# A change to a kernel

A Trainium2 kernel in Tile for eight cores. Each change is traced through the code before it is run; then its result is given, and at the end why.

## The inputs

From the reference program:

~~~python
kernel_name = 'mk_decoder_preln_d1_seqx_r4_a5c9f9'
~~~

The reference program's inputs, by name, type and shape, before any split over the cores:

~~~text
x: bfloat16 [16, 256, 256]
ctx_1024: bfloat16 [16, 256, 256]
L0_attn_w_qkv: bfloat16 [256, 768]
L0_attn_w_out: bfloat16 [256, 256]
L0_attn_b_out: bfloat16 [256]
L0_xattn_ln_media_w: bfloat16 [256]
L0_xattn_ln_media_b: bfloat16 [256]
L0_xattn_ln_lat_w: bfloat16 [256]
L0_xattn_ln_lat_b: bfloat16 [256]
L0_xattn_Wq: bfloat16 [256, 512]
L0_xattn_Wk: bfloat16 [256, 512]
L0_xattn_Wv: bfloat16 [256, 512]
L0_xattn_Wout: bfloat16 [512, 256]
L0_ffn_Wm: bfloat16 [256, 256]
L0_ffn_bm: bfloat16 [256]
L0_ffn_expert_emb: bfloat16 [32, 16]
L0_ffn_W1: bfloat16 [16, 32, 128]
L0_ffn_b1: bfloat16 [16, 128]
L0_ffn_W2: bfloat16 [16, 128, 32]
L0_ffn_b2: bfloat16 [16, 32]
L0_ffn_Wo: bfloat16 [256, 256]
L0_ffn_bo: bfloat16 [256]
~~~

## The kernel

This version passes the check below.

~~~python
import contextlib
import itertools
import numpy as np
from concourse import bass, mybir
from concourse.kernels.custom_comms.operand import DstId, remote_transfer
from concourse.libnrt import (
    TRN2_NUM_CORES_PER_NODE as NODE,
    PhysicalAddress,
    get_dma_mask_from_physical,
    logical_to_physical_core_id,
)
BF = mybir.dt.bfloat16
F32 = mybir.dt.float32
ALU = mybir.AluOpType
ACTF = mybir.ActivationFunctionType
AX = mybir.AxisListType
EPS = 1e-5
RMAX = 1.0e18
RMIN = 1.0e-18
def input_shard_spec():
    sh = (("core_a", "core_b", "hbm"), None, None)
    return {"x": sh, "ctx_1024": sh}
def _const_arrays():
    eye = np.ascontiguousarray((np.eye(128, dtype=np.float32).view(np.uint32) >> 16).astype(np.uint16))
    theta = (1.0 / 10000.0 ** (np.arange(0, 16, 2, dtype=np.float32) / np.float32(16))).astype(np.float32)
    ang = np.outer(np.concatenate([np.arange(j, 256, 2) for j in range(2)]).astype(np.float32), theta)
    d = np.arange(128) % 16
    cf = np.zeros((128, 82), np.float32)
    cf[:, 0:64] = eye.view(np.float32)
    cf[:, 64:80] = -1e-6 * np.arange(16)
    for y in range(2):
        cf[:, 80 + y] = np.arange(128) // 16 % 2 == y
    rt = np.zeros((128, 2, 256), np.float32)
    rt[:, 0] = np.cos(ang).T[d % 8]
    rt[:, 1] = np.sin(ang).T[d % 8] * np.where(d < 8, -1.0, 1.0)[:, None]
    return cf, rt
def kernel(tc, ins, outs):
    nc = tc.nc
    cf_a, rt_a = _const_arrays()
    cf_d = nc.inline_tensor(cf_a, name="cftab")
    rt_d = nc.inline_tensor(rt_a, name="rttab")
    with contextlib.ExitStack() as es:
        pool = lambda n, b, **k: es.enter_context(tc.tile_pool(name=n, bufs=b, **k))
        cp = pool("const", 1)
        wp = pool("work", 2)
        rp = pool("res", 2)
        big = pool("big", 2, space=bass.MemoryType.PSUM)
        mmp = pool("mm", 2, space=bass.MemoryType.PSUM)
        def ps(g, shape, dt=F32):
            t = mmp.tile([128, 512], F32, name=f"mm{g}", tag=f"mm{g}")
            ap = t[:]
            if dt == BF:
                ap = ap.bitcast(BF)
            n = int(np.prod(shape[1:]))
            ap = ap[:, 0:n]
            if len(shape) == 3:
                ap = ap.rearrange("p (a b) -> p a b", a=shape[1])
            elif len(shape) == 4:
                ap = ap.rearrange("p (a b c) -> p a b c", a=shape[1], b=shape[2])
            return ap
        def bg():
            return big.tile([128, 2, 512], F32, name="bgt", tag="bgt")
        def mm(out, l, r, start=True, stop=True):
            nc.tensor.matmul(out, l, r, start=start, stop=stop)
        def wload(name, src, shape, q=None):
            t = cp.tile(shape, BF, name=name)
            (q or nc.sync).dma_start(out=t[:], in_=src)
            return t
        cf = cp.tile([128, 82], F32, name="cf")
        rt = cp.tile([128, 2, 256], F32, name="rt")
        x_sb = [wload("x0", ins["x"][0].rearrange("(p j) d -> p j d", j=2), [128, 2, 256])]
        nc.scalar.dma_start(out=cf[:], in_=cf_d[:])
        wqkv = cp.tile([128, 2, 768], BF, name="wqkv")
        for a, e in ((0, 512), (512, 768)):
            nc.scalar.dma_start(out=wqkv[:, :, a:e], in_=ins["L0_attn_w_qkv"].rearrange("(c p) n -> p c n", p=128)[:, :, a:e])
        x_sb.append(wload("x1i", ins["x"][1].rearrange("(p j) d -> p j d", j=2), [128, 2, 256]))
        nc.sync.dma_start(out=rt[:], in_=rt_d[:])
        c_sb = [wload(f"c{b}", ins["ctx_1024"][b].rearrange("(p j) d -> p j d", j=2), [128, 2, 256]) for b in range(2)]
        ident = cf[:, 0:64].bitcast(BF)
        nhalf = cp.tile([128, 2], F32, name="nhalf")
        nc.gpsimd.memset(nhalf[:], -0.5)
        warm = cp.tile([128, 2], F32, name="warm")
        nc.scalar.activation(warm[:], nhalf[:], ACTF.Exp)
        zero = cp.tile([128, 512], BF, name="zero")
        nc.vector.memset(zero[:].bitcast(F32), 0.0)
        vec = cp.tile([128, 128], BF, name="vec")
        nc.gpsimd.memset(vec[:].bitcast(F32), 0.0)
        wout = wload("wout", ins["L0_attn_w_out"].rearrange("(c p) n -> p c n", p=128), [128, 2, 256], nc.scalar)
        bout = wload("bout", ins["L0_attn_b_out"][:].unsqueeze(0), [1, 256], nc.scalar)
        for i, n in enumerate(["L0_xattn_ln_media_w", "L0_xattn_ln_media_b", "L0_xattn_ln_lat_w", "L0_xattn_ln_lat_b", "L0_ffn_bm"]):
            nc.sync.dma_start(out=vec[2 * i:2 * i + 2, :], in_=ins[n].rearrange("(c p) -> c p", p=128))
        nc.sync.dma_start(out=vec[10:26, :], in_=ins["L0_ffn_b1"][:, :])
        wk = wload("wk", ins["L0_xattn_Wk"].rearrange("(c p) n -> p c n", p=128), [128, 2, 512])
        wv = wload("wv", ins["L0_xattn_Wv"].rearrange("(c p) n -> p c n", p=128), [128, 2, 512])
        wq = wload("wq", ins["L0_xattn_Wq"].rearrange("(c p) n -> p c n", p=128), [128, 2, 512])
        wo2 = wload("wo2", ins["L0_xattn_Wout"].rearrange("(c p) n -> p c n", p=128), [128, 4, 256])
        wm = wload("wm", ins["L0_ffn_Wm"].rearrange("(c p) n -> p c n", p=128), [128, 2, 256])
        w1 = cp.tile([128, 16, 128], BF, name="w1")
        w2 = cp.tile([128, 16, 32], BF, name="w2")
        embD = cp.tile([128, 64], BF, name="embD")
        b2bd = cp.tile([128, 256], BF, name="b2bd")
        def load_ffn():
            nc.gpsimd.memset(embD[:].bitcast(F32), 0.0)
            nc.gpsimd.memset(b2bd[:].bitcast(F32), 0.0)
            for a in range(4):
                nc.sync.dma_start(out=embD[32 * a:32 * a + 32, 16 * a:16 * a + 16], in_=ins["L0_ffn_expert_emb"][:, :])
            for a in range(4):
                nc.sync.dma_start(out=w1[32 * a:32 * a + 32], in_=ins["L0_ffn_W1"].rearrange("e d i -> d e i"))
            nc.sync.dma_start(out=w2[:], in_=ins["L0_ffn_W2"].rearrange("e i o -> i e o"))
            for h in range(8):
                nc.sync.dma_start(out=b2bd[16 * h:16 * h + 16, 32 * h:32 * h + 32], in_=ins["L0_ffn_b2"][:, :])
            for v in va_:
                nc.gpsimd.memset(v[:, :, :, 16:17], 1.0)
            for v in xv_:
                nc.gpsimd.memset(v[:, :, :, 64:65], 1.0)
            nc.gpsimd.memset(ones[:], 1.0)
            nc.gpsimd.memset(ones_r[:], 1.0)
        wo = cp.tile([128, 2, 256], BF, name="wo")
        bo = cp.tile([1, 256], BF, name="bo")
        va_ = [cp.tile([128, 2, 16, 17], BF, name=f"va{b}") for b in range(2)]
        xv_ = [cp.tile([128, 4, 8, 65], BF, name=f"xv{b}") for b in range(2)]
        RC = cp.tile([128, 2, 2, 24], F32, name="RC")
        ones = cp.tile([128, 1], BF, name="ones")
        ones_r = cp.tile([1, 128], BF, name="ones_r")
        vecT = cp.tile([128, 26], F32, name="vecT")
        b2T = cp.tile([128, 2, 128], BF, name="b2T")
        b2wo = cp.tile([128, 256], BF, name="b2wo")
        wr = cp.tile([128, 2, 512], BF, name="wr")
        for i in range(2):
            nc.scalar.copy(wr[:].rearrange("p c (h y d) -> p c h y d", y=2, d=8)[:, :, :, i, :], wqkv[:, :, 0:512].rearrange("p c (h y d) -> p c h y d", y=2, d=8)[:, :, :, 1 - i, :])
        def setup_x():
            pv = ps(0, [128, 128], BF)
            nc.tensor.transpose(pv, vec[:], ident)
            nc.vector.tensor_copy(vecT[:], pv[:, 0:26])
        def setup_ffn():
            nc.sync.dma_start(out=wo[:], in_=ins["L0_ffn_Wo"].rearrange("(c p) n -> p c n", p=128))
            nc.sync.dma_start(out=bo[:], in_=ins["L0_ffn_bo"][:].unsqueeze(0))
            pb = ps(1, [128, 2, 128], BF)
            for c in range(2):
                nc.tensor.transpose(pb[:, c], b2bd[:, 128 * c:128 * c + 128], ident)
            nc.vector.tensor_copy(b2T[:], pb)
            pw = ps(1, [128, 256])
            for c in range(2):
                mm(pw, b2T[:, c], wo[:, c, :], c == 0, c == 1)
            nc.vector.tensor_copy(b2wo[:], pw)
        def warm_up(n):
            t = ps(1, [128, 512])
            for _ in range(n):
                mm(t, zero[:, 0:128], zero[:])
        def stats(src, j, mv):
            st = wp.tile([128, 6], F32, name="st", tag="st", bufs=4)
            nc.vector.bn_stats(st[:], src)
            nc.vector.bn_aggr(mv[:, j, :], st[:])
        def ln_factor(mv, tag, double=False):
            ve = wp.tile([128, 2], F32, name="ve", tag="ve" + tag)
            nc.vector.tensor_scalar(ve[:], mv[:, :, 1], 1.0 + EPS if double else 1.0, EPS * EPS if double else EPS, op0=ALU.mult, op1=ALU.add)
            rs = wp.tile([128, 2], F32, name="rs", tag="rs" + tag)
            nc.gpsimd.tensor_tensor(rs[:], ve[:], nhalf[:, 0:2], op=ALU.pow)
            return mv, rs
        def ln_stats(src, tag):
            mv = wp.tile([128, 2, 2], F32, name="mv", tag="mv" + tag)
            for j in range(2):
                stats(src[:, j, :], j, mv)
            return ln_factor(mv, tag)
        def ln_apply(b, src, st):
            mv, rs = st
            xn = wp.tile([128, 2, 256], BF, name="xn", tag="xn")
            for j in range(2):
                nc.vector.tensor_scalar(xn[:, j, :], src[:, j, :], mv[:, j, 0:1], rs[:, j:j + 1], op0=ALU.subtract, op1=ALU.mult)
            pt = ps(b, [128, 2, 256], BF)
            for c in range(2):
                for j in range(2):
                    nc.tensor.transpose(pt[:, c, 128 * j:128 * j + 128], xn[:, j, 128 * c:128 * c + 128], ident)
            return pt
        def run(*gens):
            for g in gens:
                for _ in g:
                    pass
        S = [dict() for _ in range(2)]
        def attn_norm(b):
            pt = ln_apply(b, x_sb[b][:], S[b]["st"])
            xnT = wp.tile([128, 2, 256], BF, name="xnT", tag="xnT")
            nc.scalar.copy(xnT[:], pt)
            S[b].update(xnT=xnT, qk=cp.tile([128, 2, 2, 256], BF, name=f"qk{b}"), qT=cp.tile([128, 2, 2, 256], BF, name=f"qT{b}"))
        def attn_qk(b, c2):
            xnT = S[b]["xnT"]
            if (b, c2) == (0, 0):
                t = bg()
                parts = [(slice(0, 2), t[:])]
                outs_ = [t[:, i] for i in range(2)]
            else:
                parts = [(slice(i, i + 1), ps(b, [128, 1, 512])) for i in range(2)]
                outs_ = [p[1][:, 0] for p in parts]
            for i, t in enumerate(outs_):
                o = 256 * i + 128 * c2
                for c in range(2):
                    mm(t[:, 0:256], wqkv[:, c, o:o + 128], xnT[:, c, :], c == 0, c == 1)
                for c in range(2):
                    mm(t[:, 256:512], wr[:, c, o:o + 128], xnT[:, c, :], c == 0, c == 1)
            S[b]["qkp", c2] = parts
        def attn_rope(b, c2):
            qk, qT = S[b]["qk"], S[b]["qT"]
            t1 = wp.tile([128, 2, 256], BF, name="t1", tag="t1")
            t2 = wp.tile([128, 2, 256], BF, name="t2", tag="t2")
            for sl, t in S[b]["qkp", c2]:
                n = sl.stop - sl.start
                nc.vector.tensor_tensor(t1[:, sl], t[:, :, 0:256], rt[:, 0].unsqueeze(1).to_broadcast([128, n, 256]), op=ALU.mult)
                nc.vector.tensor_tensor(t2[:, sl], t[:, :, 256:512], rt[:, 1].unsqueeze(1).to_broadcast([128, n, 256]), op=ALU.mult)
            nc.vector.tensor_tensor(qk[:, c2], t1[:], t2[:], op=ALU.add)
            for y in range(2):
                nc.vector.tensor_scalar(qT[:, c2, y], qk[:, c2, 0], cf[:, 80 + y:81 + y], None, op0=ALU.mult)
        def attn_v(b):
            xnT = S[b]["xnT"]
            pvv = ps(b, [128, 2, 256])
            for j in range(2):
                for c in range(2):
                    mm(pvv[:, j], xnT[:, c, 128 * j:128 * j + 128], wqkv[:, c, 512:768], c == 0, c == 1)
            nc.vector.tensor_copy(va_[b][:, :, :, 0:16], pvv.rearrange("p j (h d) -> p j h d", d=16))
        def new_P():
            return wp.tile([128, 8192], BF, name="P", tag="P")
        def attn_scores(b):
            P = S[b]["P"] = new_P()
            qT, kT = S[b]["qT"], S[b]["qk"]
            for c in range(2):
                for r2 in range(2):
                    for kt in range(2):
                        t = bg()
                        for ri in range(2):
                            r = 2 * r2 + ri
                            mm(t[:, ri, :], kT[32 * r:32 * r + 32, c, 1, 128 * kt:128 * kt + 128], qT[32 * r:32 * r + 32, c].rearrange("p y t -> p (y t)"))
                        o = 4096 * kt + 2048 * c + 1024 * r2
                        nc.scalar.activation(P[:, o:o + 1024], t[:].rearrange("p r q -> p (r q)"), ACTF.Exp, scale=0.25)
                        yield
        def safe_block(b, s_ps, n, scale, dsts):
            nm = wp.tile([128, 1], F32, name="snm", tag="snm")
            nc.vector.tensor_reduce(nm[:], s_ps, axis=AX.X, op=ALU.max, negate=True)
            nc.vector.tensor_scalar(nm[:], nm[:], scale, None, op0=ALU.mult)
            e = wp.tile([128, 512], BF, name="sex", tag="sex", bufs=1)
            nc.scalar.activation(e[:, 0:n], s_ps, ACTF.Exp, bias=nm[:], scale=scale)
            pt = ps(b, [128, n], BF)
            for k in range(n // 128):
                nc.tensor.transpose(pt[:, 128 * k:128 * k + 128], e[:, 128 * k:128 * k + 128], ident)
            nc.vector.tensor_copy(dsts, pt.rearrange("p (k q) -> p k q", q=128))
        def attn_scores_safe(b):
            P = S[b]["P"] = new_P()
            qT, kT = S[b]["qT"], S[b]["qk"]
            Pv = P[:].rearrange("p (k h q) -> p k h q", k=2, h=16)
            for j in range(2):
                for h in range(16):
                    c, r, y = h // 8, (h // 2) % 4, h % 2
                    sp = ps(b, [128, 256])
                    mm(sp, qT[32 * r:32 * r + 32, c, y, 128 * j:128 * j + 128], kT[32 * r:32 * r + 32, c, 1, :])
                    safe_block(b, sp, 256, 0.25, Pv[:, :, h, 128 * j:128 * j + 128])
        def attn_out(b):
            s = S[b]
            va = va_[b]
            Pv = s["P"][:].rearrange("p (k h q) -> p k h q", k=2, h=16)
            x1 = s["x1"] = rp.tile([128, 2, 256], F32, name="x1", tag="x1")
            os_, oTs = [], []
            for j in range(2):
                po = ps(b, [128, 16, 17])
                for c in range(2):
                    for h in range(8 * c, 8 * c + 8):
                        for kt in range(2):
                            mm(po[:, h, :], Pv[:, kt, h, 128 * j:128 * j + 128], va[:, kt, h, :], kt == 0, kt == 1)
                    if c == 0:
                        yield
                rc = RC[:, b, j, 0:16]
                nc.vector.reciprocal(rc, po[:, :, 16])
                o = wp.tile([128, 16, 16], BF, name="o", tag="o", bufs=4)
                nc.vector.tensor_tensor(o[:], po[:, :, 0:16], rc.unsqueeze(2).to_broadcast([128, 16, 16]), op=ALU.mult)
                os_.append(o)
                yield
            for j in range(2):
                pt2 = ps(b, [128, 2, 128], BF)
                for c in range(2):
                    nc.tensor.transpose(pt2[:, c, :], os_[j][:].rearrange("p h d -> p (h d)")[:, 128 * c:128 * c + 128], ident)
                oT = wp.tile([128, 2, 128], BF, name="oT", tag="oT")
                nc.vector.tensor_copy(oT[:], pt2)
                oTs.append(oT)
                yield
            mv = s["zmv"] = wp.tile([128, 2, 2], F32, name="mv", tag="mvz")
            for j in range(2):
                py = ps(b, [128, 256])
                mm(py, ones_r[:], bout[:], True, False)
                for c in range(2):
                    mm(py, oTs[j][:, c, :], wout[:, c, :], False, c == 1)
                nc.vector.tensor_tensor(x1[:, j, :], py, x_sb[b][:, j, :], op=ALU.add)
                stats(x1[:, j, :], j, mv)
                yield
        def x_ctx(b):
            s = S[b]
            s["cst"] = ln_stats(c_sb[b][:], "c")
            kv = wp.tile([128, 2, 512], BF, name="kv", tag="kv")
            xk = wp.tile([128, 4, 512], BF, name="xk", tag="xk")
            s.update(kv=kv, xk=xk, xv=xv_[b])
            yield
            pt = ln_apply(b, c_sb[b][:], s["cst"])
            yield
            for c in range(2):
                nc.vector.tensor_scalar(kv[:, c, 0:256], pt[:, c, :], vecT[:, 0 + c:1 + c], vecT[:, 2 + c:3 + c], op0=ALU.mult, op1=ALU.add)
            yield
            for m2 in range(2):
                x_k(b, 0, m2)
                yield
            yield from x_v(b, 0)
        def x_k(b, half, m2):
            kv, xk = S[b]["kv"], S[b]["xk"]
            pk = ps(b, [128, 2, 256])
            for mi in range(2):
                m = 2 * m2 + mi
                for c in range(2):
                    mm(pk[:, mi, :], wk[:, c, 128 * m:128 * m + 128], kv[:, c, 256 * half:256 * half + 256], c == 0, c == 1)
            nc.vector.tensor_copy(xk[:, 2 * m2:2 * m2 + 2, 256 * half:256 * half + 256], pk)
        def x_v(b, half):
            kv, xv = S[b]["kv"], S[b]["xv"]
            for k2 in range(2):
                kt = 2 * half + k2
                pvv = ps(b, [128, 512])
                for c in range(2):
                    mm(pvv, kv[:, c, 128 * kt:128 * kt + 128], wv[:, c, :], c == 0, c == 1)
                nc.vector.tensor_copy(xv[:, kt, :, 0:64], pvv.rearrange("p (h d) -> p h d", d=64))
                yield
        def x_norm(b):
            s = S[b]
            st = ln_factor(s["zmv"], "z", True)
            yield
            pt = ln_apply(b, s["x1"][:], st)
            yield
            for c in range(2):
                nc.vector.tensor_scalar(s["kv"][:, c, 256:512], pt[:, c, :], vecT[:, 4 + c:5 + c], vecT[:, 6 + c:7 + c], op0=ALU.mult, op1=ALU.add)
            s["xq"] = wp.tile([128, 4, 256], BF, name="xq", tag="xq")
            yield
        def x_q(b, m2):
            kv, xq = S[b]["kv"], S[b]["xq"]
            pk = ps(b, [128, 2, 256])
            for mi in range(2):
                m = 2 * m2 + mi
                for c in range(2):
                    mm(pk[:, mi, :], wq[:, c, 128 * m:128 * m + 128], kv[:, c, 256:512], c == 0, c == 1)
            (nc.vector.tensor_copy if m2 else nc.scalar.copy)(xq[:, 2 * m2:2 * m2 + 2, :], pk)
        def x_scores(b, k2, m2):
            s = S[b]
            xk, xq = s["xk"], s["xq"]
            Pv = s["P"][:].rearrange("p (h k q) -> p h k q", h=8, k=4)
            for c in (2 * m2, 2 * m2 + 1):
                t = bg()
                for ki in range(2):
                    kt = 2 * k2 + ki
                    for r in range(2):
                        mm(t[:, r, 256 * ki:256 * ki + 256], xk[64 * r:64 * r + 64, c, 128 * kt:128 * kt + 128], xq[64 * r:64 * r + 64, c, :])
                nc.scalar.activation(Pv[:, 2 * c:2 * c + 2, 2 * k2:2 * k2 + 2, :].rearrange("p r k q -> p r (k q)"), t[:], ACTF.Exp, scale=0.125)
                yield
        def x_scores_safe(b):
            s = S[b]
            xk, xq = s["xk"], s["xq"]
            Pv = s["P"][:].rearrange("p (h k q) -> p h k q", h=8, k=4)
            for j in range(2):
                for h in range(8):
                    rows = slice(64 * (h % 2), 64 * (h % 2) + 64)
                    sp = ps(b, [128, 512])
                    mm(sp, xq[rows, h // 2, 128 * j:128 * j + 128], xk[rows, h // 2, :])
                    safe_block(b, sp, 512, 0.125, Pv[:, h, :, 128 * j:128 * j + 128])
        def x_out(b):
            s = S[b]
            xv, x1 = s["xv"], s["x1"]
            Pv = s["P"][:].rearrange("p (h k q) -> p h k q", h=8, k=4)
            x2 = s["x2"]
            o2 = [wp.tile([128, 8, 64], BF, name="xo", tag="xo", bufs=4) for _ in range(2)]
            for hh in range(2):
                for j in range(2):
                    po = ps(b, [128, 4, 65])
                    for h4 in range(4):
                        h = 4 * hh + h4
                        for kt in range(4):
                            mm(po[:, h4, :], Pv[:, h, kt, 128 * j:128 * j + 128], xv[:, kt, h, :], kt == 0, kt == 3)
                        if h4 == 1:
                            yield
                    rc = RC[:, b, j, 16 + 4 * hh:20 + 4 * hh]
                    nc.vector.reciprocal(rc, po[:, :, 64])
                    nc.vector.tensor_tensor(o2[j][:, 4 * hh:4 * hh + 4, :], po[:, :, 0:64], rc.unsqueeze(2).to_broadcast([128, 4, 64]), op=ALU.mult)
                    yield
            oTs = []
            for j in range(2):
                pt2 = ps(b, [128, 4, 128], BF)
                for c in range(4):
                    nc.tensor.transpose(pt2[:, c, :], o2[j][:].rearrange("p h d -> p (h d)")[:, 128 * c:128 * c + 128], ident)
                oT = wp.tile([128, 4, 128], BF, name="xoT", tag="xoT")
                nc.vector.tensor_copy(oT[:], pt2)
                oTs.append(oT)
                yield
            mv = s["fmv"] = wp.tile([128, 2, 2], F32, name="mv", tag="mvf")
            for j in range(2):
                py = ps(b, [128, 256])
                for c in range(4):
                    mm(py, oTs[j][:, c, :], wo2[:, c, :], c == 0, c == 3)
                nc.vector.tensor_tensor(x2[:, j, :], py, x1[:, j, :], op=ALU.add)
                stats(x2[:, j, :], j, mv)
                yield
        def bad_flag():
            rcf = RC[:].rearrange("p b j h -> p (b j h)")
            fx = wp.tile([128, 2], F32, name="fmx", tag="fmx")
            nc.vector.tensor_reduce(fx[:, 0:1], rcf, axis=AX.X, op=ALU.max)
            nc.vector.tensor_reduce(fx[:, 1:2], rcf, axis=AX.X, op=ALU.min)
            g1 = wp.tile([128, 1], F32, name="fg1", tag="fg1")
            nc.vector.tensor_scalar(g1[:], fx[:, 0:1], RMAX, None, op0=ALU.is_le)
            nc.vector.scalar_tensor_tensor(good[:], fx[:, 1:2].to_broadcast([128, 32]), RMIN, g1[:].to_broadcast([128, 32]), op0=ALU.is_ge, op1=ALU.mult)
            with tc.collective(replica_groups=[list(range(8))], shared_outs=[goods[:]], sems=1) as cc:
                inc = cc.remote_dma_broadcast_einops(goods[:], good[:], remote_sem=cc.sems[0], repeat="R p f -> S p R f")
                cc.wait_inc(cc.sems[0], inc, acquire=[goods[:]])
            pf = ps(1, [128, 256])
            mm(pf[0:1, :], ones[:], goods[:].rearrange("p r f -> p (r f)"))
            ft = wp.tile([1, 1], F32, name="fft", tag="fft")
            nc.vector.tensor_reduce(ft[:], pf[0:1, :], axis=AX.X, op=ALU.add)
            fl = wp.tile([1, 1], mybir.dt.int32, name="ffl", tag="ffl")
            nc.vector.tensor_scalar(fl[:], ft[:], 128.0 * 256 - 0.5, None, op0=ALU.is_lt)
            return fl
        def rexp(x, tmp):
            nc.scalar.activation(x, x, ACTF.Tanh, scale=0.5)
            nc.vector.tensor_scalar(tmp, x, -1.0, 1.0, op0=ALU.mult, op1=ALU.add)
            nc.vector.reciprocal(tmp, tmp)
            nc.vector.scalar_tensor_tensor(x, x, 1.0, tmp, op0=ALU.add, op1=ALU.mult)
        def ffn_pre(b):
            s = S[b]
            st = ln_factor(s["fmv"], "f")
            yield
            pt = ln_apply(b, s["x2"][:], st)
            fT = wp.tile([128, 2, 256], BF, name="fT", tag="fT")
            nc.vector.tensor_copy(fT[:], pt)
            yield
            ph = ps(b, [128, 2, 256])
            for c2 in range(2):
                for c in range(2):
                    mm(ph[:, c2], wm[:, c, 128 * c2:128 * c2 + 128], fT[:, c, :], c == 0, c == 1)
            for c2 in range(2):
                nc.vector.tensor_scalar(s["hT"][:, c2, :], ph[:, c2], vecT[:, 8 + c2:9 + c2], None, op0=ALU.add)
            yield
        def ffn_route(b):
            s = S[b]
            hT, wd = s["hT"], s["wd"]
            pl = ps(b, [128, 16, 16])
            for j in range(2):
                for c in range(2):
                    mm(pl[:, 8 * j + 4 * c:8 * j + 4 * c + 4, :].rearrange("p h e -> p (h e)"), hT[:, c, 128 * j:128 * j + 128], embD[:])
            B3 = [128, 16, 16]
            f32 = lambda n, shape: wp.tile(shape, F32, name=n, tag=n)
            L, Lm, E, Et = (f32(n, B3) for n in ("L", "Lm", "E", "Et"))
            mx, sm, rs = f32("mx", [128, 2, 16]), f32("sm", [128, 16]), f32("rsm", [128, 16])
            wide = lambda a: a.unsqueeze(2).to_broadcast(B3)
            nc.vector.tensor_tensor(L[:], pl, cf[:, 64:80].unsqueeze(1).to_broadcast(B3), op=ALU.add)
            nc.vector.tensor_reduce(mx[:, 0], L[:], axis=AX.X, op=ALU.max)
            nc.gpsimd.tensor_tensor(E[:], L[:], wide(mx[:, 0]), op=ALU.subtract)
            nc.vector.tensor_tensor(Lm[:], L[:], wide(mx[:, 0]), op=ALU.is_equal)
            nc.vector.scalar_tensor_tensor(Lm[:], Lm[:], -3.0e38, L[:], op0=ALU.mult, op1=ALU.add)
            nc.vector.tensor_reduce(mx[:, 1], Lm[:], axis=AX.X, op=ALU.max)
            nc.vector.tensor_tensor(Lm[:], L[:], wide(mx[:, 1]), op=ALU.is_ge)
            rexp(E[:], Et[:])
            nc.vector.tensor_reduce(sm[:], E[:], axis=AX.X, op=ALU.add)
            nc.vector.reciprocal(rs[:], sm[:])
            nc.vector.tensor_tensor(Lm[:], Lm[:], E[:], op=ALU.mult)
            nc.vector.tensor_tensor(wd[:].rearrange("p g h e -> p (g h) e"), Lm[:], wide(rs[:]), op=ALU.mult)
            pu = ps(b, [128, 2, 128], BF)
            for j in range(2):
                nc.tensor.transpose(pu[:, j], wd[:, 2 * j:2 * j + 2].rearrange("p g h e -> p (g h e)"), ident)
            nc.vector.tensor_copy(s["wdT"][:], pu)
        def ffn(b):
            s = S[b]
            hT, wd, cmb = s["hT"], s["wd"], s["cmb"]
            for q in range(2):
                acc = wp.tile([128, 2, 4, 32], F32, name="acc", tag="acc")
                for g in range(4):
                    y = [ps(b, [128, 4, 4, 32]) for _ in range(2)]
                    for ei in range(4):
                        e = 4 * g + ei
                        t = bg()
                        for r in range(2):
                            hp = 2 * q + r
                            mm(t[:, r, :], w1[32 * hp:32 * hp + 32, e, :], hT[32 * hp:32 * hp + 32].rearrange("p c t -> p (c t)"))
                        hm = wp.tile([128, 2, 2, 256], BF, name="hm", tag="hm", bufs=6)
                        nc.scalar.activation(hm[:].rearrange("p r c t -> p r (c t)"), t[:], ACTF.Gelu, bias=vecT[:, 10 + e:11 + e])
                        for r in range(2):
                            for j in range(2):
                                for c in range(2):
                                    mm(y[r][:, 2 * j + c, ei, :], hm[:, r, c, 128 * j:128 * j + 128], w2[:, e, :])
                    Ym = wp.tile([128, 2, 4, 4, 32], BF, name="Ym", tag="Ym")
                    for r in range(2):
                        nc.vector.tensor_tensor(Ym[:, r], y[r], wd[:, :, 2 * q + r, 4 * g:4 * g + 4].unsqueeze(3).to_broadcast([128, 4, 4, 32]), op=ALU.mult)
                    y1 = wp.tile([128, 2, 4, 2, 32], BF, name="y1", tag="y1")
                    Yv, yv = Ym[:].rearrange("p r g e o -> p (r g) e o"), y1[:].rearrange("p r g e o -> p (r g) e o")
                    nc.vector.tensor_tensor(yv, Yv[:, :, 0:2], Yv[:, :, 2:4], op=ALU.add)
                    av = acc[:].rearrange("p r g o -> p (r g) o")
                    if g == 0:
                        nc.vector.tensor_tensor(av, yv[:, :, 0], yv[:, :, 1], op=ALU.add)
                        continue
                    y2 = wp.tile([128, 2, 4, 32], F32, name="y2", tag="y2")
                    nc.vector.tensor_tensor(y2[:].rearrange("p r g o -> p (r g) o"), yv[:, :, 0], yv[:, :, 1], op=ALU.add)
                    if g < 3:
                        nc.vector.tensor_tensor(acc[:], acc[:], y2[:], op=ALU.add)
                    else:
                        nc.vector.tensor_tensor(cmb[:, :, 2 * q:2 * q + 2, :].rearrange("p g r o -> p r g o"), acc[:], y2[:], op=ALU.add)
        def ffn_tail(b):
            s = S[b]
            cmb, wdT, x2, ot = s["cmb"], s["wdT"], s["x2"], s["ot"]
            cTs = []
            for j in range(2):
                pc = ps(b, [128, 2, 128], BF)
                for c in range(2):
                    nc.tensor.transpose(pc[:, c, :], cmb[:, 2 * j + c].rearrange("p h o -> p (h o)"), ident)
                cT = wp.tile([128, 2, 128], BF, name="cT", tag="cT", bufs=4)
                nc.vector.tensor_copy(cT[:], pc)
                cTs.append(cT)
            for j in range(2):
                pf = ps(b, [128, 256])
                mm(pf, ones_r[:], bo[:], True, False)
                mm(pf, wdT[:, j], b2wo[:], False, False)
                for c in range(2):
                    mm(pf, cTs[j][:, c, :], wo[:, c, :], False, c == 1)
                nc.vector.tensor_tensor(ot[:, j, :], pf, x2[:, j, :], op=ALU.add)
        every = cp.tile([128, 2, 7, 2, 256], BF, name="every")
        again = nc.dram_tensor("again", [2, 7, 128, 512], BF, kind="Internal")
        good = cp.tile([128, 32], BF, name="good")
        goods = cp.tile([128, 8, 32], BF, name="goods")
        outv = outs[0].rearrange("(r b) (p j) d -> b j p r d", b=2, j=2)
        def arms():
            for arm in tc.SwitchCoreId([mybir.EngineType.Pool, mybir.EngineType.SP], n=2 * NODE):
                phys = [logical_to_physical_core_id(arm.logical % NODE - arm.logical % 8 + r, arm.node_id_4 & 1, trn_type="TRN2") for r in range(8)]
                rank = arm.logical % 8
                assert phys[rank] == arm.pa.phys
                yield rank, phys, [get_dma_mask_from_physical(p, phys[0]) for p in phys]
        def to_root(cc, rank, phys, masks, sem, src, dst):
            pa = PhysicalAddress.from_phys(phys[0])
            cc.remote_dma_fused([remote_transfer(
                dst_ids=[DstId(rid=pa.rid, pnc=pa.pnc)], dma_engine_mask=masks[rank], remote_sem=sem.sem, src=src, dst=dst)])
        def gather(cc, b):
            ot = S[b]["ot"]
            for j in range(2):
                (nc.scalar if b else nc.sync).dma_start(out=outv[b, j, :, 0, :], in_=ot[:, j])
            for rank, phys, masks in arms():
                if rank:
                    for j in range(2):
                        to_root(cc, rank, phys, masks, cc.sems[2 * b + j], ot[:, j], every[:, b, rank - 1, j])
                else:
                    if b == 0:
                        cc.wait_entry_barrier(synchronizes=[every[:], again[:]])
                    n = sum(bin(m).count("1") for m in masks[1:])
                    for j in range(2):
                        cc.wait_inc(cc.sems[2 * b + j], n, acquire=[every[:, b, :, j]])
                        nc.sync.dma_start(out=outv[b, j, :, 1:8, :], in_=every[:, b, :, j])
        def gather_again(cc):
            for b in range(2):
                for j in range(2):
                    nc.sync.dma_start(out=outv[b, j, :, 0, :], in_=S[b]["ot"][:, j])
            for rank, phys, masks in arms():
                if rank:
                    for b in range(2):
                        to_root(cc, rank, phys, masks, cc.sems[4], S[b]["ot"][:].rearrange("p j d -> p (j d)"), again[b, rank - 1])
                else:
                    cc.wait_inc(cc.sems[4], 2 * sum(bin(m).count("1") for m in masks[1:]), acquire=[again[:]])
                    for b in range(2):
                        nc.sync.dma_start(out=outs[0].rearrange("(r b) (p j) d -> b r p (j d)", b=2, j=2)[b, 1:8], in_=again[b])
        for b in range(2):
            S[b].update(
                ot=cp.tile([128, 2, 256], BF, name=f"ot{b}"),
                x2=cp.tile([128, 2, 256], F32, name=f"x2_{b}"),
                hT=cp.tile([128, 2, 256], BF, name=f"hT{b}"),
                wd=cp.tile([128, 4, 4, 16], BF, name=f"wd{b}"),
                wdT=cp.tile([128, 2, 128], BF, name=f"wdT{b}"),
                cmb=cp.tile([128, 4, 4, 32], BF, name=f"cmb{b}"),
            )
        load_ffn()
        A, X, C, O, Z, V, U, F = ({} for _ in range(8))
        for b in range(2):
            A[b], C[b], O[b], Z[b], U[b], F[b] = attn_scores(b), x_ctx(b), attn_out(b), x_norm(b), x_out(b), ffn_pre(b)
            X[b] = itertools.chain(*(x_scores(b, k2, m2) for m2 in range(2) for k2 in range(2)))
            V[b] = x_v(b, 1)
        def go(*steps):
            for g in steps:
                next(g, None)
        with tc.manual_schedule():
            warm_up(10)
            for b in range(2):
                S[b]["st"] = ln_stats(x_sb[b][:], "a")
            attn_norm(0)
            attn_qk(0, 0)
            attn_norm(1)
            go(C[0], C[1])
            attn_qk(0, 1)
            attn_rope(0, 0)
            attn_qk(1, 0)
            go(A[0], A[0])
            attn_rope(0, 1)
            go(A[0], A[0])
            setup_x()
            go(C[0])
            attn_rope(1, 0)
            go(A[0])
            attn_v(0)
            go(A[0])
            attn_qk(1, 1)
            go(C[0], A[0], C[0], A[0], C[0])
            attn_rope(1, 1)
            go(A[1], C[0], A[1], O[0], A[1], O[0], O[0], A[1], O[0])
            go(C[0], A[1], O[0], O[0], A[1], O[0], O[0])
            attn_v(1)
            go(A[1], Z[0], A[1], C[1], Z[0], C[1])
            go(O[1], Z[0], O[1])
            S[0]["P"] = new_P()
            x_q(0, 0)
            x_k(0, 1, 0)
            go(X[0], X[0], O[1])
            x_q(0, 1)
            go(X[0], O[1], X[0])
            x_k(0, 1, 1)
            go(O[1], X[0], O[1], V[0], X[0], O[1], O[1], V[0], X[0], Z[1])
            go(C[1], X[0], C[1], Z[1], C[1], Z[1], U[0], U[0])
            S[1]["P"] = new_P()
            x_q(1, 0)
            x_k(1, 1, 0)
            go(X[1], C[1], U[0], X[1], U[0])
            x_q(1, 1)
            go(X[1], U[0], X[1], U[0])
            x_k(1, 1, 1)
            go(X[1], U[0], U[0], X[1], V[1], U[0], U[0], X[1], V[1], U[0], U[0], X[1], F[0], F[0], F[0])
        for g in (A, X, C, O, Z, V):
            run(*g.values())
        run(U[0], F[0])
        ffn_route(0)
        ffn(0)
        run(U[1], F[1])
        setup_ffn()
        ffn_route(1)
        fl = bad_flag()
        with tc.collective(replica_groups=[list(range(8))], shared_outs=[every[:], again[:]], sems=5) as cc:
            for b in range(2):
                if b:
                    ffn(b)
                ffn_tail(b)
                gather(cc, b)
            bad = nc.values_load(fl[:], min_val=0, max_val=1, skip_runtime_bounds_check_because="the flag is a comparison's result")
            with tc.If(bad != 0, preferred_fallthrough_block=False):
                for b in range(2):
                    attn_scores_safe(b)
                    run(attn_out(b), x_norm(b))
                    S[b]["P"] = new_P()
                    for m2 in range(2):
                        x_q(b, m2)
                        x_k(b, 1, m2)
                    x_scores_safe(b)
                    run(x_v(b, 1), x_out(b), ffn_pre(b))
                    ffn_route(b)
                    ffn(b)
                    ffn_tail(b)
                gather_again(cc)
~~~

## The check

Each version is built for the chip and then run in the instruction-level simulator with its race detector on. The run must end, and the outputs must be finite and agree with the reference within bounds. A version can fail by a data race, a semaphore race, a deadlock, NaN or inf, wrong values, a read of memory that it has not written, or a refusal by the build. The simulator fills memory that was never written with NaN and refuses most reads of bytes that still belong to an earlier tile. Tile gives a tile its slot at its first write; tiles of one tag take their slots in the order in which the code first writes them, while other ready work may be reordered; a deadlock over slots is found when the kernel is built. The race detector takes semaphore waits and drains, with what follows from them, as order. Queue order serves between TensorE's matmuls and transposes, except in the row-tile case below; on another engine it does not order a compute instruction's write after an earlier compute instruction's read, whatever the distance. It also counts as data races, when nothing orders them, two engines on one PSUM bank and 32-partition quadrant, reads included; two matmuls from different row tiles of one tiling mode into one bank and quadrant; and two Pool instructions in which different Q7 cores both read or both write the same 16 partitions, the cores being counted from each operand's start partition. A wait on an engine's compute instruction covers its earlier compute instructions. Most reads of SBUF or PSUM bytes last written under another tensor's name are refused, padding included.

## Change 1, to the kernel above

~~~diff
--- before.py
+++ after.py
@@ -95,7 +95,7 @@
         wq = wload("wq", ins["L0_xattn_Wq"].rearrange("(c p) n -> p c n", p=128), [128, 2, 512])
         wo2 = wload("wo2", ins["L0_xattn_Wout"].rearrange("(c p) n -> p c n", p=128), [128, 4, 256])
         wm = wload("wm", ins["L0_ffn_Wm"].rearrange("(c p) n -> p c n", p=128), [128, 2, 256])
-        w1 = cp.tile([128, 16, 128], BF, name="w1")
+        w1 = cp.tile([128, 4, 16, 128], BF, name="w1")
         w2 = cp.tile([128, 16, 32], BF, name="w2")
         embD = cp.tile([128, 64], BF, name="embD")
         b2bd = cp.tile([128, 256], BF, name="b2bd")
@@ -105,16 +105,10 @@
             for a in range(4):
                 nc.sync.dma_start(out=embD[32 * a:32 * a + 32, 16 * a:16 * a + 16], in_=ins["L0_ffn_expert_emb"][:, :])
             for a in range(4):
-                nc.sync.dma_start(out=w1[32 * a:32 * a + 32], in_=ins["L0_ffn_W1"].rearrange("e d i -> d e i"))
+                nc.sync.dma_start(out=w1[32 * a:32 * a + 32, a], in_=ins["L0_ffn_W1"].rearrange("e d i -> d e i"))
             nc.sync.dma_start(out=w2[:], in_=ins["L0_ffn_W2"].rearrange("e i o -> i e o"))
             for h in range(8):
                 nc.sync.dma_start(out=b2bd[16 * h:16 * h + 16, 32 * h:32 * h + 32], in_=ins["L0_ffn_b2"][:, :])
-            for v in va_:
-                nc.gpsimd.memset(v[:, :, :, 16:17], 1.0)
-            for v in xv_:
-                nc.gpsimd.memset(v[:, :, :, 64:65], 1.0)
-            nc.gpsimd.memset(ones[:], 1.0)
-            nc.gpsimd.memset(ones_r[:], 1.0)
         wo = cp.tile([128, 2, 256], BF, name="wo")
         bo = cp.tile([1, 256], BF, name="bo")
         va_ = [cp.tile([128, 2, 16, 17], BF, name=f"va{b}") for b in range(2)]
@@ -143,6 +137,13 @@
             for c in range(2):
                 mm(pw, b2T[:, c], wo[:, c, :], c == 0, c == 1)
             nc.vector.tensor_copy(b2wo[:], pw)
+        def set_ones():
+            for v in va_:
+                nc.gpsimd.memset(v[:, :, :, 16:17], 1.0)
+            for v in xv_:
+                nc.gpsimd.memset(v[:, :, :, 64:65], 1.0)
+            nc.gpsimd.memset(ones[:], 1.0)
+            nc.gpsimd.memset(ones_r[:], 1.0)
         def warm_up(n):
             t = ps(1, [128, 512])
             for _ in range(n):
@@ -197,7 +198,8 @@
                     mm(t[:, 0:256], wqkv[:, c, o:o + 128], xnT[:, c, :], c == 0, c == 1)
                 for c in range(2):
                     mm(t[:, 256:512], wr[:, c, o:o + 128], xnT[:, c, :], c == 0, c == 1)
-            S[b]["qkp", c2] = parts
+                S[b]["qkp", c2] = parts
+                yield
         def attn_rope(b, c2):
             qk, qT = S[b]["qk"], S[b]["qT"]
             t1 = wp.tile([128, 2, 256], BF, name="t1", tag="t1")
@@ -225,6 +227,7 @@
                 for r2 in range(2):
                     for kt in range(2):
                         t = bg()
+                        mm(t[:, 0, :], zero[:, 0:128], zero[:])
                         for ri in range(2):
                             r = 2 * r2 + ri
                             mm(t[:, ri, :], kT[32 * r:32 * r + 32, c, 1, 128 * kt:128 * kt + 128], qT[32 * r:32 * r + 32, c].rearrange("p y t -> p (y t)"))
@@ -288,38 +291,38 @@
                 nc.vector.tensor_tensor(x1[:, j, :], py, x_sb[b][:, j, :], op=ALU.add)
                 stats(x1[:, j, :], j, mv)
                 yield
-        def x_ctx(b):
+        def x_ctx(b, g):
             s = S[b]
             s["cst"] = ln_stats(c_sb[b][:], "c")
             kv = wp.tile([128, 2, 512], BF, name="kv", tag="kv")
             xk = wp.tile([128, 4, 512], BF, name="xk", tag="xk")
             s.update(kv=kv, xk=xk, xv=xv_[b])
             yield
-            pt = ln_apply(b, c_sb[b][:], s["cst"])
+            pt = ln_apply(g, c_sb[b][:], s["cst"])
             yield
             for c in range(2):
                 nc.vector.tensor_scalar(kv[:, c, 0:256], pt[:, c, :], vecT[:, 0 + c:1 + c], vecT[:, 2 + c:3 + c], op0=ALU.mult, op1=ALU.add)
             yield
             for m2 in range(2):
-                x_k(b, 0, m2)
-                yield
-            yield from x_v(b, 0)
-        def x_k(b, half, m2):
+                x_k(b, 0, m2, 1)
+                yield
+            yield from x_v(b, 0, 1)
+        def x_k(b, half, m2, g=None, act=False):
             kv, xk = S[b]["kv"], S[b]["xk"]
-            pk = ps(b, [128, 2, 256])
+            pk = ps(b if g is None else g, [128, 2, 256])
             for mi in range(2):
                 m = 2 * m2 + mi
                 for c in range(2):
                     mm(pk[:, mi, :], wk[:, c, 128 * m:128 * m + 128], kv[:, c, 256 * half:256 * half + 256], c == 0, c == 1)
-            nc.vector.tensor_copy(xk[:, 2 * m2:2 * m2 + 2, 256 * half:256 * half + 256], pk)
-        def x_v(b, half):
+            (nc.scalar.copy if act else nc.vector.tensor_copy)(xk[:, 2 * m2:2 * m2 + 2, 256 * half:256 * half + 256], pk)
+        def x_v(b, half, g=None, act=False):
             kv, xv = S[b]["kv"], S[b]["xv"]
             for k2 in range(2):
                 kt = 2 * half + k2
-                pvv = ps(b, [128, 512])
+                pvv = ps(b if g is None else g, [128, 512])
                 for c in range(2):
                     mm(pvv, kv[:, c, 128 * kt:128 * kt + 128], wv[:, c, :], c == 0, c == 1)
-                nc.vector.tensor_copy(xv[:, kt, :, 0:64], pvv.rearrange("p (h d) -> p h d", d=64))
+                (nc.scalar.copy if act else nc.vector.tensor_copy)(xv[:, kt, :, 0:64], pvv.rearrange("p (h d) -> p h d", d=64))
                 yield
         def x_norm(b):
             s = S[b]
@@ -475,7 +478,7 @@
                         t = bg()
                         for r in range(2):
                             hp = 2 * q + r
-                            mm(t[:, r, :], w1[32 * hp:32 * hp + 32, e, :], hT[32 * hp:32 * hp + 32].rearrange("p c t -> p (c t)"))
+                            mm(t[:, r, :], w1[:, hp, e, :], hT[:].rearrange("p c t -> p (c t)"))
                         hm = wp.tile([128, 2, 2, 256], BF, name="hm", tag="hm", bufs=6)
                         nc.scalar.activation(hm[:].rearrange("p r c t -> p r (c t)"), t[:], ACTF.Gelu, bias=vecT[:, 10 + e:11 + e])
                         for r in range(2):
@@ -567,60 +570,61 @@
                 wdT=cp.tile([128, 2, 128], BF, name=f"wdT{b}"),
                 cmb=cp.tile([128, 4, 4, 32], BF, name=f"cmb{b}"),
             )
-        load_ffn()
-        A, X, C, O, Z, V, U, F = ({} for _ in range(8))
+        A, X, C, O, Z, V, U, F, Q = ({} for _ in range(9))
         for b in range(2):
-            A[b], C[b], O[b], Z[b], U[b], F[b] = attn_scores(b), x_ctx(b), attn_out(b), x_norm(b), x_out(b), ffn_pre(b)
-            X[b] = itertools.chain(*(x_scores(b, k2, m2) for m2 in range(2) for k2 in range(2)))
+            A[b], C[b], O[b], Z[b], U[b], F[b] = attn_scores(b), x_ctx(b, b), attn_out(b), x_norm(b), x_out(b), ffn_pre(b)
+            X[b] = itertools.chain(*(x_scores(b, k2, m2) for m2 in range(2) for k2 in (1, 0)))
             V[b] = x_v(b, 1)
+            for c in range(2):
+                Q[b, c] = attn_qk(b, c)
         def go(*steps):
             for g in steps:
                 next(g, None)
+        set_ones()
         with tc.manual_schedule():
             warm_up(10)
             for b in range(2):
                 S[b]["st"] = ln_stats(x_sb[b][:], "a")
+            for a in range(4):
+                nc.gpsimd.memset(w1[:, a].rearrange("p e i -> p (e i)").bitcast(F32), 0.0)
             attn_norm(0)
-            attn_qk(0, 0)
+            go(Q[0, 0], Q[0, 0])
             attn_norm(1)
-            go(C[0], C[1])
-            attn_qk(0, 1)
+            go(Q[0, 1], Q[0, 1])
             attn_rope(0, 0)
-            attn_qk(1, 0)
+            go(Q[1, 0], Q[1, 0])
             go(A[0], A[0])
             attn_rope(0, 1)
+            go(C[0], A[0], A[0])
+            attn_rope(1, 0)
+            attn_v(0)
             go(A[0], A[0])
+            go(Q[1, 1], A[0], Q[1, 1], C[0], A[0])
             setup_x()
-            go(C[0])
-            attn_rope(1, 0)
-            go(A[0])
-            attn_v(0)
-            go(A[0])
-            attn_qk(1, 1)
-            go(C[0], A[0], C[0], A[0], C[0])
+            go(A[1], C[0])
             attn_rope(1, 1)
-            go(A[1], C[0], A[1], O[0], A[1], O[0], O[0], A[1], O[0])
-            go(C[0], A[1], O[0], O[0], A[1], O[0], O[0])
+            go(A[1], O[0], O[0], A[1], O[0], O[0], A[1])
+            go(C[0], O[0], O[0], A[1], O[0], C[0], O[0])
             attn_v(1)
-            go(A[1], Z[0], A[1], C[1], Z[0], C[1])
-            go(O[1], Z[0], O[1])
+            go(A[1], A[1], Z[0], A[1], C[0], Z[0], C[0], Z[0])
+            go(O[1], O[1])
             S[0]["P"] = new_P()
             x_q(0, 0)
-            x_k(0, 1, 0)
-            go(X[0], X[0], O[1])
+            x_k(0, 1, 0, act=True)
+            go(O[1], X[0], X[0], O[1], X[0], O[1], X[0], O[1])
             x_q(0, 1)
-            go(X[0], O[1], X[0])
             x_k(0, 1, 1)
-            go(O[1], X[0], O[1], V[0], X[0], O[1], O[1], V[0], X[0], Z[1])
-            go(C[1], X[0], C[1], Z[1], C[1], Z[1], U[0], U[0])
+            go(X[0], O[1], X[0], O[1], X[0], C[1], X[0], Z[1])
+            go(V[0], C[1], Z[1], V[0], C[1], Z[1])
+            go(U[0])
             S[1]["P"] = new_P()
             x_q(1, 0)
             x_k(1, 1, 0)
-            go(X[1], C[1], U[0], X[1], U[0])
+            go(X[1], X[1], C[1], U[0], C[1], U[0], X[1], U[0], X[1])
             x_q(1, 1)
-            go(X[1], U[0], X[1], U[0])
             x_k(1, 1, 1)
-            go(X[1], U[0], U[0], X[1], V[1], U[0], U[0], X[1], V[1], U[0], U[0], X[1], F[0], F[0], F[0])
+            go(X[1], U[0], X[1], U[0], U[0], X[1], C[1], X[1], C[1], U[0], V[1], U[0], U[0], V[1], U[0], U[0], F[0], F[0], F[0])
+        load_ffn()
         for g in (A, X, C, O, Z, V):
             run(*g.values())
         run(U[0], F[0])
~~~

### Trace

1. The hunks in order.
   - `w1` grows from [128,16,128] to [128,4,16,128], 4096 to 16384 bytes per partition; its four DMAs now target `w1[32*a:32*a+32, a]`.
   - The ones memsets move from `load_ffn` to `set_ones`.
   - `attn_qk` becomes a generator with a yield per `i`.
   - `attn_scores` gains `mm(t[:, 0, :], zero[:, 0:128], zero[:])` on bank 0 of each `bgt` tile.
   - `x_ctx`, `x_k` and `x_v` take a PSUM tag `g`, and optionally ScalarE evacuation.
   - `ffn` contracts over 128 rows.
   - `X` visits k2 in order (1, 0); `Q` holds the qk generators.
   - The manual schedule is rewritten with four `w1` memsets, and `load_ffn()` moves behind it.

2. Space. Const tiles: before `w1` about 21.7 KB, then `w1` 16384, `xv` 8320, `qk`/`qT` 8192, `every` 14336, the per-batch dict 12288; in all about 91.0 KB. Work: `P` 32768, `hm` 12288, `xk` 8192, the four routing tiles 8192, the rest about 42 KB; about 104 KB. `x1` is 4096. The total is near 199,100 bytes against about 208 KiB. About 13 KB remain, so it fits. PSUM stays at 4 banks of `bgt` plus two each of `mm0` and `mm1`.

3. `w1` contents. Does a K=128 product read unwritten rows? For a=0, 1 and 3, `nc.gpsimd.memset(w1[:, a]...bitcast(F32), 0.0)` covers all 128 partitions of 2048 bf16, i.e. 1024 fp32. `load_ffn()` later writes rows 32a..32a+31 of block a; that write-after-write is tracked by Tile. So block hp holds W1 on rows 32hp.. and zeros elsewhere. `hT[:]` is written in full by `ffn_pre` (c2=0 and 1, 128 partitions each) and is finite. The sum equals the old K=32 product. Source and destination are both [32,16,128].

4. The moved ones. Readers are `attn_out` (`va` column 16, `ones_r`), `x_out` (`xv` column 64), `bad_flag` and `ffn_tail` (`ones_r`). `set_ones()` stands before the manual block, hence before all of them. It is called after `va_`, `xv_` and `ones` exist. `load_ffn` now feeds only `embD`, `w1`, `w2` and `b2bd`, first read in `ffn_route(0)`, `ffn` and `setup_ffn`, all later.

5. The dummy matmul. Operands: `zero` is a [128,512] bf16 tile fully memset as fp32; the output is one 2 KiB bank. The next matmul there starts with `start=True` and covers all 512 columns on 128 partitions, so zeros or stale bits do not survive.
   Do the two race? For r2=0 the follower is r=0, for r2=1 it is r=2 at rows 64..95. The dummy spans all 128 rows, so it is in full-array mode, while the follower is in 32-row mode. The stated conflict needs different row tiles of one tiling mode, and here the modes differ and the rows overlap. The Trainium skill states that matmuls start and complete in program order. ri=1 goes to bank 1 as before. This closes, with a residue over how the detector names row tiles.

6. `attn_qk` stepping. Every Q is called twice: i=0 then i=1. Both PSUM parts are made on the first call, and `S[b]["qkp", c2] = parts` is set before each yield. Ropes follow both calls: Q[0,0] before rope(0,0), Q[0,1] before rope(0,1), Q[1,0] before rope(1,0), Q[1,1] before rope(1,1).

7. Slots, first part. Question: does a third tile of a tag come before an open one is read out?
   - `mm0`: norm(0) closed; Q[0,1] opens two; rope(0,1) reads them before `attn_v(0)`. C[0] step 2 opens one `pt`; `setup_x` takes the other slot and closes; C[0] step 3 reads `pt`. Then O[0] opens `po` in pairs of steps.
   - `mm1`: warm-up, norm(1); Q[1,0] opens two, closed by rope(1,0); Q[1,1] opens two, closed by rope(1,1). C[0] steps 4 and 5 come after that, each closing in itself.
   - `bgt`: Q[0,0] holds one until rope(0,0), before the first A[0].
   No third tile meets two open ones.

8. Data in this part. A[0] steps 1–4 use c=0, ready after rope(0,0); steps 5–8 come after rope(0,1). A[1] step 1 needs rope(1,0), and step 5 comes after rope(1,1). C[0] step 3 needs `vecT`; `setup_x()` is the line before. O[0] begins after A[0] step 8. Z[0] starts after O[0] step 8, when both halves of `zmv` exist.

9. X[0]. `new_P` number 3 reuses the slot whose readers, O[0] steps 1–4, are earlier. The first two X[0] steps use k2=1, m2=0: half 1 of `xk` rows 0–1, written by `x_k(0, 1, 0, act=True)`, and `xq` by `x_q(0, 0)`. The next two use half 0, from C[0] step 4. Steps 5–8 follow `x_q(0, 1)` and `x_k(0, 1, 1)`. All 8 regions of P are written before U[0], and V[0] runs twice before U[0].

10. The tight `mm1` place: `go(V[0], C[1], Z[1], V[0], C[1], Z[1])`. C[1] step 2 opens a `pt`, Z[1] step 2 a second; V[0] uses `mm0`. C[1] step 3 and Z[1] step 3 read both before any further `mm1` tile. Z[1] writes `kv`, which C[1] step 1 created.

11. X[1] and the end. P number 4 takes the slot read by O[1] steps 1–4, already done. X[1] steps 1–2 use half 1 from `x_k(1, 1, 0)`; C[1] steps 4 and 5 write half 0 before steps 3–4. Step 7 (k2=0, m2=1) follows C[1] step 5. C[1] steps 6–7 and V[1] fill `xv` before U[1]. U[0] gets 12 steps and then F[0] three, so `fmv` is complete. Inside U[0], one `mm0` `po` is open across other tags only.

12. Other operands. ScalarE copying PSUM to bf16 SBUF is legal. Pool touches no PSUM; the memsets start at partition 0 and write disjoint bytes. `gather` and its semaphores are unchanged. The safe branch calls `x_k(b, 1, m2)` and `x_v(b, 1)` with defaults, so they use tag b.

13. Weighing. No fault followed from any step. The riskiest new access is the dummy matmul before a 32-row tile; the following `start=True` write and the differing tiling mode close it. The forecast is a pass, with some doubt left on that detector rule.

Verdict before the run: it passes the check (chance of passing: 86 in 100).

### Result

The version passed the check.

## Why change 1 passed

A near version read memory that it had not written, or went out of bounds:

~~~text
concourse.bass_interp.WorkerFailure: Worker process crashed during simulation: 1 (exit code 1), 2 (exit code 1), 3 (exit code 1), 4 (exit code 1), 5 (exit code 1), 6 (exit code 1), 7 (exit code 1), 8 (exit code 1)
Worker 1 raised RuntimeError: Attempt to read data for sbuf tensor va0_158 (id: 30) accessed memory that's partially uninitialized
(The other workers' errors are in this exception's `raised`, and on stderr.)
~~~

From that version to this one:

~~~diff
--- before.py
+++ after.py
@@ -110,12 +110,4 @@
             for h in range(8):
                 nc.sync.dma_start(out=b2bd[16 * h:16 * h + 16, 32 * h:32 * h + 32], in_=ins["L0_ffn_b2"][:, :])
-            for a in range(4):
-                nc.gpsimd.memset(w1[:, a].rearrange("p e i -> p (e i)").bitcast(F32), 0.0)
-            for v in va_:
-                nc.gpsimd.memset(v[:, :, :, 16:17], 1.0)
-            for v in xv_:
-                nc.gpsimd.memset(v[:, :, :, 64:65], 1.0)
-            nc.gpsimd.memset(ones[:], 1.0)
-            nc.gpsimd.memset(ones_r[:], 1.0)
         wo = cp.tile([128, 2, 256], BF, name="wo")
         bo = cp.tile([1, 256], BF, name="bo")
@@ -146,4 +138,11 @@
                 mm(pw, b2T[:, c], wo[:, c, :], c == 0, c == 1)
             nc.vector.tensor_copy(b2wo[:], pw)
+        def set_ones():
+            for v in va_:
+                nc.gpsimd.memset(v[:, :, :, 16:17], 1.0)
+            for v in xv_:
+                nc.gpsimd.memset(v[:, :, :, 64:65], 1.0)
+            nc.gpsimd.memset(ones[:], 1.0)
+            nc.gpsimd.memset(ones_r[:], 1.0)
         def warm_up(n):
             t = ps(1, [128, 512])
@@ -582,8 +581,11 @@
             for g in steps:
                 next(g, None)
+        set_ones()
         with tc.manual_schedule():
             warm_up(10)
             for b in range(2):
                 S[b]["st"] = ln_stats(x_sb[b][:], "a")
+            for a in range(4):
+                nc.gpsimd.memset(w1[:, a].rearrange("p e i -> p (e i)").bitcast(F32), 0.0)
             attn_norm(0)
             go(Q[0, 0], Q[0, 0])
~~~

The place most easily broken is the ones column of `va0`. `attn_v` writes only `va_[b][:, :, :, 0:16]`, but `attn_out` multiplies by `va[:, kt, h, :]`, all 17 columns. Column 16 comes only from `nc.gpsimd.memset(v[:, :, :, 16:17], 1.0)`. Before the change that memset sat in `load_ffn()`, called ahead of the manual block, which protected it. The change moves `load_ffn()` behind the block; `set_ones()`, called before it, keeps the write ahead of the read.

The near version shows what this prevents. Its memsets were still inside `load_ffn`, and no differing line moves that call, so it came after the manual block. The first `O[0]` step then read column 16 unwritten: `sbuf tensor va0_158 ... partially uninitialized`. The message names the tensor, and `attn_out` is the only code that reads `va_`. The rule is the check's: a version can fail by a read of memory that it has not written, as this matmul's read of `va` does.

The same lines hid a second fault. The `w1` memsets followed the W1 DMAs in `load_ffn`, so zeros would have erased the weights. The run shown stops at `va0` and does not show this. Here the memsets precede `load_ffn()`, so the DMAs land last.

The trace in hindsight. The forecast was right. Step 4 decided it: it names the readers of the moved ones, `va` column 16 and `ones_r` in `attn_out` and `xv` column 64 in `x_out` among them, and places `set_ones()` ahead of them all. Step 3 closed the `w1` order, though it names only a=0, 1 and 3; the loop clears a=2 as well. The recounts agree: 16384 bytes for `w1`, 8 PSUM banks, 8 steps of `A[0]` before `O[0]`, 12 steps of `U[0]` before `F[0]`. Step 5 left open how the detector names row tiles for the dummy matmul; the pass settles that for the simulator only. No chip run is shown.

To carry over. When a setup helper moves behind its consumers, list each constant it writes with its first reader, and keep early ones such as a ones column in a call before that reader. Where zero fill and DMA share a tile, check that the fill comes first.
